# A change to a kernel

A Trainium2 kernel in Tile for eight cores. Each change is traced through the code before it is run; then its result is given, and at the end why.

## The inputs

From the reference program:

~~~python
kernel_name = 'mk_vit_tower_d1_tok_img512_r4_a38f97'
~~~

The reference program's inputs, by name, type and shape, before any split over the cores:

~~~text
x: bfloat16 [128, 64, 64, 3]
L0_tok_conv_w: bfloat16 [16, 16, 15, 128]
L0_tok_conv_b: bfloat16 [128]
L0_tok_gamma: bfloat16 [128]
L0_tok_beta: bfloat16 [128]
L0_tok_dense_w: bfloat16 [128, 128]
L0_tok_dense_b: bfloat16 [128]
L0_attn_wq: bfloat16 [128, 128]
L0_attn_bq: bfloat16 [128]
L0_attn_wk: bfloat16 [128, 128]
L0_attn_bk: bfloat16 [128]
L0_attn_wv: bfloat16 [128, 128]
L0_attn_bv: bfloat16 [128]
L0_attn_wg: bfloat16 [128, 128]
L0_attn_bg: bfloat16 [128]
L0_ffn_gate_w: bfloat16 [64, 128]
L0_ffn_w1: bfloat16 [64, 128, 64]
L0_ffn_w3: bfloat16 [64, 128, 64]
L0_ffn_w2: bfloat16 [64, 64, 128]
L0_ffn_sw1: bfloat16 [128, 128]
L0_ffn_sw3: bfloat16 [128, 128]
L0_ffn_sw2: bfloat16 [128, 128]
~~~

## The kernel

This version passes the check below.

~~~python
import numpy as np
import ml_dtypes
from concourse import bass, mybir
from concourse.libnrt import PhysicalAddress, get_dma_mask_from_physical, logical_to_physical_core_id
BF = mybir.dt.bfloat16
F32 = mybir.dt.float32
I32 = mybir.dt.int32
ACT = mybir.ActivationFunctionType
ALU = mybir.AluOpType
ALL8 = [list(range(8))]
def input_shard_spec():
    return {"x": (("core_a", "core_b", "hbm"), None, None, None)}
ORDER = (
    "MT0 SG0 si0 RC0 S_0 MI0 si1 RT0 DD0 RR0 SC0 cp0 G00 ga3 G01 si2 gb3 mu0 GC0 GC1 cp1 mu2 tp0 cu0 si3 "
    "sa0 mu1 GT0 ga4 ss0 gb4 si4 mu3 ga5 si5 sm0 gb5 cp4 ga6 mu5 gb6 si6 ga7 mu4 gb7 si7 mu6 so0 ga8 gb8 "
    "si8 mu7 ga9 gb9 gt0 si9 ga10 mu8 gb10 si10 ga11 mu9 gb11 gt1 si11 w20 mu10 ga12 cp11 gb12 gt2 ga13 "
    "si12 mu11 gb13 ga14 si13 mu12 w22 si14 w23 gt4 gt9 gb14 cp13 ga15 gb15 gt6 cp14 w25 w24 mu13 cp15 "
    "gt8 w27 mu14 w26 si15 gt10 w28 w29 gt14 w21 gt12 w211 w210 mu15 w212 w213 gt15 w214 w215 "
)
COPY = {0: "CP", 1: "CP", 4: "CP", 11: "CP", 13: "CP", 14: "CV", 15: "CV"}
POOL_GATE = (0, 1, 9, 14)
PAIR = (2, 4, 6, 10, 12)
def _decay():
    j, i = np.arange(128) % 64, np.arange(64)
    same = (j[:, None] // 16) == (i[None, :] // 16)
    rel = j[:, None] % 16 - i[None, :] % 16
    dec = np.zeros((128, 4, 2, 64), np.float32)
    for a in range(4):
        for s in range(2):
            g = 1.0 - 2.0 ** (-5.0 - (2 * a + s))
            dec[:, a, s, :] = np.where(same & (rel >= 0), g ** np.maximum(rel, 0), 0.0) / 4.0
    return dec.reshape(128, 512)
def kernel(tc, ins, outs):
    with tc.manual_schedule(), tc.sbuf_pool(name="main", bufs=1) as pool, tc.psum_pool(name="ps", bufs=1) as ps:
        with tc.sbuf_pool(name="wk", bufs=6) as wk:
            _body(tc, ins, outs, pool, ps, wk)
def _body(tc, ins, outs, pool, ps, wk):
    nc = tc.nc
    out = outs[0]
    before = np.zeros((8, 8), np.float32)
    for r in range(8):
        before[r, :r] = 1.0
    d_dec = nc.inline_tensor(_decay(), "c_dec")
    gt_dram = nc.dram_tensor("gt_scratch", [64, 256], BF)
    d_before = nc.inline_tensor(before.astype(ml_dtypes.bfloat16), "c_before")
    x, cw = ins["x"], ins["L0_tok_conv_w"]
    def sb(shape, dt, name):
        return pool.tile(shape, dt, name=name)
    Xn = sb([128, 8, 192], BF, "Xn")
    Xs = sb([128, 3, 4, 8, 16], BF, "Xs")
    Xh = sb([128, 4, 96], BF, "Xh")
    xT = sb([128, 3, 2, 64, 4], BF, "xT")
    xhT = sb([96, 2, 64, 4], BF, "xhT")
    cwt = sb([128, 2, 1920], BF, "cwt")
    Wh = sb([96, 2, 128], BF, "Wh")
    Whi = sb([128, 2, 384], BF, "Whi")
    Wlo = sb([128, 2, 384], BF, "Wlo")
    wide = sb([128, 384], BF, "wide")
    side = sb([128, 2, 128], BF, "side")
    so = sb([128, 256], BF, "so")
    idf = sb([128, 128], F32, "idf")
    mean_w = sb([128, 128], F32, "mean_w")
    dec = sb([128, 4, 2, 64], F32, "dec")
    cen = sb([128, 128], F32, "cen")
    sq = sb([128, 256], BF, "sq")
    rb = sb([128, 256], F32, "rb")
    mrow = sb([1, 8], BF, "mrow")
    rows = sb([3, 128], BF, "rows")
    brow = sb([1, 688], BF, "brow")
    wq = sb([128, 4, 128], BF, "wq")
    gw = sb([64, 128], BF, "gw")
    dw = sb([128, 128], BF, "dw")
    sw = sb([128, 3, 128], BF, "sw")
    W1 = sb([128, 64, 64], BF, "W1")
    W3 = sb([128, 64, 64], BF, "W3")
    W2 = sb([128, 16, 2, 128], BF, "W2")
    warm = sb([128, 512], BF, "warm")
    wT = sb([128, 560], BF, "wT")
    cols = sb([128, 3], F32, "cols")
    hm = sb([128, 4], F32, "hm")
    hc = sb([128, 2, 128], F32, "hc")
    junk = sb([128, 128], F32, "junk")
    betab = sb([128, 1], BF, "betab")
    A = sb([128, 131], F32, "A")
    B2 = sb([128, 128], F32, "B2")
    yS = sb([128, 256], F32, "yS")
    yQ = sb([128, 256], F32, "yQ")
    h = sb([128, 2, 128], F32, "h")
    hperm = sb([128, 2, 128], F32, "hperm")
    zt = sb([128, 2, 128], F32, "zt")
    zhi = sb([128, 256], BF, "zhi")
    zlo = sb([128, 256], BF, "zlo")
    c32 = sb([128, 256], F32, "c32")
    gw32 = sb([128, 64], F32, "gw32")
    st = sb([128, 64], F32, "st")
    epsc = sb([128, 2], F32, "epsc")
    qT = sb([128, 2, 256], F32, "qT")
    kT = sb([128, 2, 256], F32, "kT")
    v = sb([128, 2, 2, 128], F32, "v")
    sg = sb([128, 256], F32, "sg")
    gT = sb([128, 2, 2, 64], F32, "gT")
    Sm = sb([128, 4, 2, 2, 64], F32, "Sm")
    top = sb([128, 2, 8], F32, "top")
    sel = sb([128, 2, 64], BF, "sel")
    G0 = sb([128, 2, 64], F32, "G0")
    Gc = sb([128, 2, 64], BF, "Gc")
    sm = sb([128, 3, 2, 2], F32, "sm")
    rt = sb([128, 2, 1], F32, "rt")
    sc = sb([128, 2, 2], F32, "sc")
    mine = sb([1, 64], BF, "mine")
    every = sb([1, 8, 64], BF, "every")
    GT = sb([64, 256], BF, "GT")
    cumT = sb([64, 256], F32, "cumT")
    thr = sb([64, 1], F32, "thr")
    H = sb([128, 16, 2, 256], BF, "H")
    Gb = sb([128, 16, 256], BF, "Gb")
    hs = sb([128, 256], BF, "hs")
    res = sb([128, 2, 128], BF, "res")
    allr = [sb([128, 8, 256], BF, f"allr{k}") for k in range(3)]
    idb = wide[:, 128:256]
    strict, ones = so[:, 0:128], so[:, 128:256]
    xf = x[:, :, :, :].rearrange("b r w c -> (b r) (w c)")
    cwr = cw[:, :, :, :].rearrange("(k i) j s d -> (i j) k (s d)", k=2)
    xp = xf.rearrange("(p i) (j e) -> p i j e", i=16, j=4)
    Xh2 = Xh[:].rearrange("(p h) j e -> h p j e", h=2)
    def row_in(eng, dst, name):
        eng.dma_start(out=dst, in_=ins[name][:].rearrange("(o d) -> o d", o=1))
    nc.vector.memset(warm[:], 0.0)
    nc.vector.memset(Xh[:], 0.0)
    nc.sync.dma_start(out=Xn[:], in_=xf.rearrange("(p i) e -> p i e", i=8))
    for s0, s1 in ((0, 3), (3, 4), (4, 5)):
        for k in range(2):
            nc.sync.dma_start(out=cwt[:, k, 384 * s0 : 384 * s1], in_=cwr[:, k, 384 * s0 : 384 * s1])
    for i, n in enumerate(["L0_tok_gamma", "L0_tok_conv_b", "L0_tok_beta"]):
        row_in(nc.scalar, rows[i : i + 1, :], n)
    nc.scalar.preload_act_table_set("natural_log_exp_and_others")
    nc.gpsimd.memset(wide[:], 0.0)
    nc.gpsimd.affine_select(wide[:], wide[:], [[1, 384]], ALU.not_equal, 1.0, base=-128, channel_multiplier=-1)
    nc.gpsimd.dma_start(out=Xh2[0, 1:64, :, 0:48], in_=xp[0:63, 15])
    nc.gpsimd.dma_start(out=Xh2[1, 0:63, :, 0:48], in_=xp[1:64, 0])
    for k in range(2):
        r, s = (0, 3) if k == 0 else (15, 4)
        nc.gpsimd.dma_start(out=Wh[0:48, k, :], in_=cw[r, :, 3 * s : 3 * s + 3, :])
        for q, s, jj in ((48, 1, 0), (72, 2, 15)):
            nc.gpsimd.dma_start(out=Wh[q : q + 24, k, :], in_=cw[8 * k : 8 * k + 8, jj, 3 * s : 3 * s + 3, :])
    nc.gpsimd.memset(so[:], 1.0)
    nc.gpsimd.affine_select(strict, strict, [[1, 128]], ALU.is_gt, 0.0, base=0, channel_multiplier=-1)
    nc.vector.memset(epsc[:, 0:1], 1e-3)
    nc.vector.memset(epsc[:, 1:2], 1e-5)
    wT3 = wT[:, 0:432].rearrange("p (w x) -> p w x", x=144)
    nc.vector.memset(wT3[:, :, 128:144], 0.0)
    nc.vector.memset(brow[:], 0.0)
    nc.vector.memset(mean_w[:], 1.0 / 128)
    nc.vector.memset(A[:, 128:129], 1.0 / 128)
    nc.vector.memset(A[:, 129:130], -1.0 / 128)
    nc.vector.tensor_copy(side[:, 0], wide[:, 129:257])
    nc.vector.tensor_copy(side[:, 1], wide[:, 127:255])
    nc.vector.memset(side[:, 0].rearrange("p (i j) -> p i j", j=16)[:, :, 15], 0.0)
    nc.vector.memset(side[:, 1].rearrange("p (i j) -> p i j", j=16)[:, :, 0], 0.0)
    nc.vector.tensor_copy(idf[:], idb)
    def expert_in(dst, name, c):
        e = slice(16 * c, 16 * c + 16)
        nc.sync.dma_start(out=dst[:, e, :], in_=ins[name][e].rearrange("e d h -> d e h"))
    nc.sync.dma_start(out=dw[:], in_=ins["L0_tok_dense_w"][:, :])
    row_in(nc.sync, brow[:, 560:688], "L0_tok_dense_b")
    for i, n in enumerate(["L0_attn_wq", "L0_attn_wk"]):
        nc.sync.dma_start(out=wq[:, i, :], in_=ins[n][:, :])
    expert_in(W1, "L0_ffn_w1", 0)
    for i, n in enumerate(["L0_attn_wg", "L0_attn_wv"]):
        nc.sync.dma_start(out=wq[:, 2 + i, :], in_=ins[n][:, :])
    nc.sync.dma_start(out=gw[:], in_=ins["L0_ffn_gate_w"][:, :])
    row_in(nc.sync, brow[:, 0:128], "L0_attn_bq")
    row_in(nc.sync, brow[:, 144:272], "L0_attn_bk")
    expert_in(W3, "L0_ffn_w3", 0)
    row_in(nc.sync, brow[:, 432:560], "L0_attn_bv")
    row_in(nc.sync, brow[:, 288:416], "L0_attn_bg")
    expert_in(W1, "L0_ffn_w1", 1)
    nc.sync.dma_start(out=dec[:].rearrange("p a s i -> p (a s i)"), in_=d_dec[:, :])
    expert_in(W3, "L0_ffn_w3", 1)
    for i, n in enumerate(["L0_ffn_sw1", "L0_ffn_sw3", "L0_ffn_sw2"]):
        nc.sync.dma_start(out=sw[:, i, :], in_=ins[n][:, :])
    for c in range(2, 4):
        expert_in(W1, "L0_ffn_w1", c)
        expert_in(W3, "L0_ffn_w3", c)
    for c in range(2):
        nc.sync.dma_start(
            out=W2[:, 8 * c : 8 * c + 8, :, :],
            in_=ins["L0_ffn_w2"][32 * c : 32 * c + 32].rearrange("(q e) (h t) d -> (e h) q t d", e=4, t=2),
        )
    pid = nc.sync.partition_id()
    nc.sync.dma_start(out=mrow[:], in_=d_before[bass.ds(pid, 1), :])
    def heat(dst, n):
        for _ in range(n):
            nc.tensor.matmul(dst, lhsT=warm[:, 0:128], rhs=warm[:], start=True, stop=True, skip_group_check=True)
    heat(ps.tile([128, 512], F32, name="b7")[:], 7)
    def plane(c):
        return Xn[:].rearrange("p i (j w c) -> p c j i w", j=4, c=3)[:, c]
    def edge(w0):
        a = Xn[:, :, w0 : w0 + 3]
        return bass.AP(a.tensor, a.offset, [list(a.ap[0]), [48, 3], [192, 8], [1, 3]])
    nc.vector.tensor_copy(Xs[:, 0], plane(0))
    nc.scalar.copy(Xs[:, 1], plane(1))
    nc.vector.tensor_copy(Xs[:, 2], plane(2))
    nc.vector.tensor_copy(Xh[:, 1:4, 48:72].rearrange("p j (i c) -> p j i c", c=3), edge(45))
    nc.vector.tensor_copy(Xh[:, 0:3, 72:96].rearrange("p j (i c) -> p j i c", c=3), edge(48))
    quad = tc.psum_pool(name="quad", bufs=1)
    ps4 = quad.__enter__()
    cv = [ps4.tile([128, 1024], BF, name=f"c{c}") for c in range(4)]
    def to_cols(dst, c):
        src = cv[c][0 : dst.shape[0], 0:512].rearrange("p (j t h) -> p j t h", j=4, h=2)
        return dst.rearrange("p h t j -> p j t h"), src
    wsum = [ps.tile([128, 384], F32, name=f"b{4 + k}") for k in range(2)]
    def presum(k, kk, s, o, first=False, last=False):
        lhsT = side[:, s - 1] if s in (1, 2) else wide[:, o : o + 128]
        nc.tensor.matmul(
            wsum[k][:], lhsT=lhsT, rhs=cwt[:, kk, 384 * s : 384 * s + 384], start=first, stop=last, skip_group_check=True
        )
    for c in (0, 2, 1):
        for pj in range(4):
            nc.tensor.transpose(cv[c][:, 128 * pj : 128 * pj + 128], Xs[:, c, pj].rearrange("p i w -> p (i w)"), idb)
    for c, copy in ((0, nc.vector.tensor_copy), (1, nc.scalar.copy), (2, nc.vector.tensor_copy)):
        copy(*to_cols(xT[:, c], c))
    for k in range(2):
        presum(k, k, 0, 128, first=True)
        presum(k, k, 1, 0)
        presum(k, k, 2, 0)
    mps = ps.tile([128, 512], F32, name="b7")
    nc.tensor.matmul(mps[:, 0:3], lhsT=rows[:], rhs=idb[0:3, 0:3], start=True, stop=True)
    nc.vector.tensor_copy(cols[:], mps[:, 0:3])
    nc.vector.tensor_copy(betab[:], cols[:, 2:3])
    nc.vector.tensor_scalar(A[:, 0:128], dw[:], cols[:, 0:1], None, op0=ALU.mult)
    for k in range(2):
        presum(k, k, 3, 144)
    presum(0, 1, 3, 16)
    presum(0, 0, 4, 112, last=True)
    presum(1, 1, 4, 112)
    presum(1, 0, 4, 240, last=True)
    for pj in range(4):
        nc.tensor.transpose(cv[3][0:96, 128 * pj : 128 * pj + 128], Xh[:, pj, :], idb)
    nc.tensor.matmul(mps[:, 128:256], lhsT=mean_w[:], rhs=A[:, 0:128], start=True, stop=True)
    for k in range(2):
        nc.scalar.copy(Whi[:, k, :], wsum[k][:])
        nc.vector.tensor_sub(Wlo[:, k, :], wsum[k][:], Whi[:, k, :])
    d, s_ = to_cols(xhT[:], 3)
    nc.scalar.copy(d, s_)
    xhe = xhT[0:48].rearrange("p h (b q) j -> p h b q j", q=4)
    nc.gpsimd.memset(xhe[:, 0, :, 0, :], 0.0)
    nc.gpsimd.memset(xhe[:, 1, :, 3, :], 0.0)
    nc.gpsimd.memset(v[:], 0.0)
    nc.gpsimd.tensor_scalar(cen[:], idf[:], 1.0 / 128, None, op0=ALU.subtract)
    for a in allr:
        nc.gpsimd.memset(a[:], 0.0)
    yps = ps.tile([128, 256], F32, name="b6")
    for w in (Whi, Wlo):
        for k in range(2):
            for c in range(3):
                nc.tensor.matmul(
                    yps[:], lhsT=w[:, k, 128 * c : 128 * c + 128], rhs=xT[:, c, k].rearrange("p t j -> p (t j)"),
                    start=(w is Whi and k + c == 0), stop=False,
                )
        if w is Whi:
            nc.vector.tensor_sub(A[:, 0:128], A[:, 0:128], mps[:, 128:256])
            nc.vector.tensor_reduce(A[:, 130:131], A[:, 0:128], axis=mybir.AxisListType.X, op=ALU.add)
            nc.vector.tensor_scalar(A[:, 130:131], A[:, 130:131], 1.0 / 128, None, op0=ALU.mult)
            nc.vector.tensor_scalar(A[:, 0:128], A[:, 0:128], A[:, 130:131], None, op0=ALU.subtract)
    for k in range(2):
        nc.tensor.matmul(yps[:], lhsT=Wh[:, k, :], rhs=xhT[:, k].rearrange("p t j -> p (t j)"), start=False, stop=(k == 1))
    for i in range(2):
        r = slice(128 * i, 128 * i + 128)
        nc.vector.tensor_scalar(yS[:, r], yps[:, r], cols[:, 1:2], None, op0=ALU.add)
        nc.scalar.activation(yQ[:, r], yS[:, r], ACT.Square)
    nc.tensor.matmul(mps[:, 256:384], lhsT=betab[:].to_broadcast([128, 128]), rhs=dw[:], start=True, stop=False)
    nc.tensor.matmul(mps[:, 256:384], lhsT=ones[0:1, :], rhs=brow[:, 560:688], start=False, stop=True)
    U = ps.tile([128, 2, 132], F32, name="b4")
    E2 = ps.tile([128, 2], F32, name="b5")
    for i in range(2):
        nc.tensor.matmul(U[:, i, 0:131], lhsT=yS[:, 128 * i : 128 * i + 128], rhs=A[:], start=True, stop=True)
    nc.vector.tensor_copy(B2[:], mps[:, 256:384])
    for i in range(2):
        nc.vector.tensor_scalar(st[:, i : i + 1], U[:, i, 128:129], U[:, i, 129:130], 1e-3, op0=ALU.mult, op1=ALU.add)
    nc.vector.tensor_reduce(hm[:, 0:1], B2[:], axis=mybir.AxisListType.X, op=ALU.add)
    nc.vector.tensor_scalar(hm[:, 0:1], hm[:, 0:1], 1.0 / 128, None, op0=ALU.mult)
    nc.vector.tensor_scalar(B2[:], B2[:], hm[:, 0:1], None, op0=ALU.subtract)
    for i in range(2):
        nc.tensor.matmul(E2[:, i : i + 1], lhsT=yQ[:, 128 * i : 128 * i + 128], rhs=mean_w[:, 0:1], start=True, stop=True)
    for i in range(2):
        nc.scalar.activation(st[:, 4 + i : 5 + i], E2[:, i : i + 1], ACT.Ln, bias=st[:, i : i + 1])
    nc.scalar.activation(st[:, 6:8], st[:, 4:6], ACT.Exp, scale=-0.5)
    for i in range(4):
        nc.tensor.transpose(cv[3 * (i < 3)][:, 512 + 128 * (i % 3) : 640 + 128 * (i % 3)], wq[:, i, :], idb)
    nc.tensor.transpose(cv[0][:, 640:704], gw[:], idb[0:64, 0:64])
    for i in range(2):
        nc.vector.scalar_tensor_tensor(hc[:, i, :], U[:, i, 0:128], st[:, 6 + i : 7 + i], B2[:], op0=ALU.mult, op1=ALU.add)
    heat(ps.tile([128, 512], F32, name="b6")[:], 6)
    def mm(o, l, r, start=False, stop=False):
        nc.tensor.matmul(o, lhsT=l, rhs=r, start=start, stop=stop, skip_group_check=True)
    qps = ps.tile([128, 2, 256], F32, name="b7")
    kps = ps.tile([128, 2, 256], F32, name="b4")
    zps1 = [ps.tile([128, 128], F32, name=n)[:] for n in ("b5", "b6")]
    o1 = ones[0:1, :]
    ob = o1.rearrange("p (a n) -> p a n", a=1).to_broadcast([1, 2, 128])
    qkg = [(0, qps), (144, kps)]
    def halves(p):
        return p.rearrange("p (a n) -> p a n", a=2)
    def bias_rows(grp):
        for o, dst in grp:
            for s in range(2):
                mm(halves(dst[:, s, :]), brow[:, o + 16 * s : o + 16 * s + 128], ob, start=(s == 0))
    bias_rows(qkg[0:1])
    nc.scalar.activation(junk[:], hc[:, 0, :], ACT.Square, accum_out=st[:, 8:9])
    nc.vector.scalar_tensor_tensor(zt[:, 1, :], hc[:, 1, :], 1.0, hc[:, 1, :], op0=ALU.mult, op1=ALU.mult, accum_out=st[:, 9:10])
    for i in range(2):
        nc.vector.tensor_scalar(hm[:, 2 + i : 3 + i], U[:, i, 130:131], st[:, 6 + i : 7 + i], hm[:, 0:1], op0=ALU.mult, op1=ALU.add)
    nc.scalar.activation(st[:, 10:12], st[:, 8:10], ACT.Ln, scale=1.0 / 128, bias=epsc[:, 1:2])
    nc.scalar.activation(st[:, 12:14], st[:, 10:12], ACT.Exp, scale=-0.5)
    nc.scalar.copy(wT[:, 432:560], cv[0][:, 512:640])
    nc.scalar.copy(gw32[:], cv[0][:, 640:704])
    for i in range(2):
        nc.vector.tensor_scalar(zt[:, i, :], hc[:, i, :], st[:, 12 + i : 13 + i], None, op0=ALU.mult)
        nc.tensor.transpose(zps1[i], zt[:, i, :], idf[:])
    bias_rows(qkg[1:2])
    nc.vector.tensor_copy(wT3[:, :, 0:128], cv[3][:, 512:896].rearrange("p (w x) -> p w x", x=128))
    for i in range(2):
        r = slice(128 * i, 128 * i + 128)
        if i == 0:
            nc.scalar.copy(zhi[:, r], zps1[i])
        else:
            nc.vector.tensor_copy(zhi[:, r], zps1[i])
    for i in range(2):
        r = slice(128 * i, 128 * i + 128)
        nc.vector.tensor_sub(zlo[:, r], zps1[i], zhi[:, r])
    for i in range(2):
        nc.vector.tensor_scalar(h[:, i, :], hc[:, i, :], hm[:, 2 + i : 3 + i], None, op0=ALU.add)
    for k in range(2):
        for i in range(2):
            nc.sync.dma_start(out=hperm[64 * k : 64 * k + 64, i, :], in_=h[i::2, k, :])
    def project(o, dst, z):
        for s in range(2):
            mm(dst[:, s, :], wT[:, o + 16 * s : o + 16 * s + 128], z[:], stop=(z is zlo))
    for z in (zhi, zlo):
        for o, dst in reversed(qkg):
            project(o, dst, z)
    gps = ps.tile([128, 256], F32, name="b6")
    vps = ps.tile([128, 2, 128], F32, name="b5")
    mm(halves(gps[:]), brow[:, 288:416], ob, start=True)
    for z in (zhi, zlo):
        mm(gps[:], wT[:, 288:416], z[:], stop=(z is zlo))
    for i in range(2):
        mm(vps[:, i, :], o1, brow[:, 432:560], start=(i == 0))
    for z in (zhi, zlo):
        for i in range(2):
            mm(vps[:, i, :], z[:, 128 * i : 128 * i + 128], wT[:, 432:560], stop=(z is zlo))
    nc.vector.tensor_copy(kT[:], kps[:])
    nc.scalar.copy(qT[:], qps[:])
    nc.scalar.activation(sg[:], gps[:], ACT.Exp, scale=-1.0)
    nc.scalar.activation(sg[:], sg[:], ACT.Ln, bias=1.0)
    quad.__exit__(None, None, None)
    quad = tc.psum_pool(name="quad1", bufs=1)
    ps4 = quad.__enter__()
    Sp = ps4.tile([128, 4, 512], F32, name="S4")
    for i in range(2):
        for s in range(2):
            for g in range(2):
                for a in range(4):
                    r = slice(128 * i + 64 * g, 128 * i + 64 * g + 64)
                    c = 128 * i + 64 * s
                    nc.tensor.matmul(
                        Sp[64 * g : 64 * g + 64, a, c : c + 64],
                        lhsT=kT[32 * a : 32 * a + 16, s, r], rhs=qT[32 * a : 32 * a + 16, s, r],
                        start=True, stop=True, tile_position=(32 * a, 64 * g),
                    )
    nc.scalar.activation(sg[:], sg[:], ACT.Exp, scale=-1.0)
    for k in range(2):
        vin = vps[:].rearrange("p i (a s d) -> p i a s d", s=2, d=16)[:, :, :, k, :]
        nc.scalar.copy(v[:, :, k, :].rearrange("p i (a s d) -> p i a s d", s=2, d=16)[:, :, :, k, :], vin)
    for i in range(2):
        nc.vector.tensor_mul(Sm[:, :, i], Sp[:, :, 128 * i : 128 * i + 128].rearrange("p a (s t) -> p a s t", s=2), dec[:])
    nc.vector.tensor_mul(sg[:], sg[:], gps[:])
    heat(ps.tile([128, 512], F32, name="b7")[:], 1)
    cT = ps.tile([128, 256], F32, name="b5")
    for i in range(2):
        mm(cT[:, 128 * i : 128 * i + 128], hc[:, i, :], idf[:], start=(i == 0))
    O = [ps.tile([128, 2, 64], F32, name=n) for n in ("b7", "b4")]
    for i in range(2):
        for a in range(4):
            for s in range(2):
                for g in range(2):
                    r = slice(64 * g, 64 * g + 64)
                    nc.tensor.matmul(
                        O[g][32 * a : 32 * a + 32, i, :], lhsT=v[r, i, s, 32 * a : 32 * a + 32], rhs=Sm[r, a, i, s, :],
                        start=(s == 0), stop=(s == 1), tile_position=(64 * g, 32 * a),
                    )
    sgv = sg[:].rearrange("p (i g t) -> p i g t", i=2, g=2)
    for g in range(2):
        nc.vector.tensor_mul(gT[:, :, g, :], sgv[:, :, g, :], O[g][:])
    cg = cT[:].rearrange("p (i g t) -> p i g t", i=2, g=2)
    for g in range(2):
        mm(cg[:, :, g, :], cen[:], gT[:, :, g, :], stop=(g == 1))
    quad.__exit__(None, None, None)
    quad = tc.psum_pool(name="quad2", bufs=1)
    ps1 = quad.__enter__()
    Zt = ps1.tile([128, 512], F32, name="r0")
    Lt = ps1.tile([128, 322], F32, name="r1")
    oacc = Zt[:, 0:256].rearrange("p (i d) -> p i d", i=2)
    cps = Zt[0:64, 256:512]
    L = Lt[:, 0:128].rearrange("p (i e) -> p i e", i=2)
    cnt = Lt[0:1, 128:192]
    gtp = Lt[0:64, 192:320].bitcast(BF)
    off = Lt[0:64, 320:321]
    varb = ps.tile([128, 256], F32, name="b7")
    rtok = ps1.tile([128, 2], F32, name="r3")
    def residual(i):
        mm(oacc[:, i, :], gT[:].rearrange("p i g t -> p (i g t)")[:, i:256:2], idf[:], start=(i == 0))
    nc.scalar.activation(sq[:], cT[:], ACT.Square)
    residual(0)
    mm(varb[:], ones, sq[:], start=True, stop=True)
    nc.vector.tensor_copy(c32[:], cT[:])
    nc.scalar.activation(rb[:], varb[:], ACT.Ln, scale=1.0 / 128, bias=epsc[:, 1:2])
    nc.scalar.activation(rb[:], rb[:], ACT.Exp, scale=-0.5)
    nc.scalar.activation(st[:, 32:33], rb[:, 0:1], ACT.Silu)
    residual(1)
    for i in range(2):
        mm(L[:, i, :], c32[:, 128 * i : 128 * i + 128], gw32[:], start=(i == 0), stop=True)
    for i in range(2):
        mm(rtok[:, i : i + 1], rb[0:1, 128 * i : 128 * i + 128], idf[0:1, 0:1], start=(i == 0), stop=True)
    m, mt, s = sm[:, 0], sm[:, 1], sm[:, 2]
    nc.vector.tensor_mul(zhi[:], c32[:], rb[:])
    for i in range(2):
        nc.vector.max(top[:, i, :], L[:, i, :])
    nc.vector.tensor_scalar(sel[:, 0, :], L[:, 0, :], top[:, 0, 1:2], None, op0=ALU.is_ge)
    nc.vector.tensor_scalar(sel[:, 1, :], L[:, 1, :], top[:, 1, 1:2], None, op0=ALU.is_ge)
    for i in range(2):
        nc.vector.tensor_scalar(m[:, i, :], top[:, i, 0:2], rtok[:, i : i + 1], 1e37, op0=ALU.mult, op1=ALU.min)
    ab = {}
    ring = [((ps, "b4"), (ps, "b6")), ((ps1, "r2"), (ps1, "r3")), ((ps, "b5"), (ps, "b7"))]
    def slot(k, i):
        if i == 0:
            ring.append(ring.pop(0))
            ab[k] = [None, None, ring[-1]]
        p, n = ab[k][2][i]
        ab[k][i] = p.tile([128, 2, 256], F32, name=n)
        return ab[k][i]
    def up(q, i):
        o = slot(q, i)
        for t in range(2):
            l = (W1, W3)[i][:, 4 * q : 4 * q + 4, :].rearrange("d e h -> d (e h)")[:, t:256:2]
            nc.tensor.matmul(o[:, t, :], lhsT=l, rhs=zhi[:], start=True, stop=True)
    def gemm(q):
        up(q, 0)
        up(q, 1)
    bs = {}
    def task(k, q):
        if k in ("ga", "gb"):
            up(q, k == "gb")
        elif k == "si":
            nc.scalar.activation(H[:, q], ab[q][0][:], ACT.Silu)
        elif k == "cp":
            bs[q] = wk.tile([128, 2, 256], BF, name="bs")
            nc.scalar.copy(bs[q][:], ab[q][1][:])
        elif k == "mu":
            eng = nc.gpsimd if COPY.get(q) == "CP" else nc.vector
            eng.tensor_mul(H[:, q], H[:, q], bs[q][:] if q in COPY else ab[q][1][:])
        elif k == "gt":
            eng = nc.gpsimd if q in POOL_GATE else nc.vector
            n = 2 if q in PAIR else 1
            g = Gb[:, q : q + n, :].rearrange("p q (o t) -> p q o t", o=1).to_broadcast([128, n, 2, 256])
            eng.tensor_mul(H[:, q : q + n], H[:, q : q + n], g)
        elif k == "w2":
            for t in range(2):
                for i in range(2):
                    mm(oacc[:, i, :], H[:, q, t, i:256:2], W2[:, q, t, :], stop=True)
        elif k == "sa":
            for t in range(2):
                nc.tensor.matmul(slot("s", t)[:, 0, :], lhsT=sw[:, t, :], rhs=zhi[:], start=True, stop=True)
        elif k == "ss":
            nc.scalar.activation(hs[:], ab["s"][0][:, 0, :], ACT.Silu)
        elif k == "sm":
            nc.vector.tensor_mul(hs[:], hs[:], ab["s"][1][:, 0, :])
        elif k == "so":
            for i in range(2):
                mm(oacc[:, i, :], hs[:, i:256:2], sw[:, 2, :])
        elif k == "SG":
            nc.scalar.activation(s, m, ACT.Silu)
        elif k == "MT":
            nc.vector.tensor_scalar(mt, m, 2e-30, None, op0=ALU.add)
        elif k == "RC":
            nc.vector.reciprocal(mt, mt)
        elif k == "S_":
            nc.vector.scalar_tensor_tensor(s, s, 1e-30, mt, op0=ALU.add, op1=ALU.mult)
        elif k == "RT":
            nc.vector.scalar_tensor_tensor(rt[:], s[:, :, 0:1], 1e-20, s[:, :, 1:2], op0=ALU.add, op1=ALU.add)
        elif k == "RR":
            nc.vector.reciprocal(rt[:], rt[:])
        elif k == "DD":
            nc.vector.tensor_sub(s[:, :, 0], s[:, :, 0], s[:, :, 1])
        elif k == "SC":
            nc.vector.scalar_tensor_tensor(sc[:], s, 2.5, rt[:].to_broadcast([128, 2, 2]), op0=ALU.mult, op1=ALU.mult)
        elif k == "G0":
            nc.vector.tensor_scalar(G0[:, q, :], L[:, q, :], top[:, q, 0:1], sc[:, q, 0:1], op0=ALU.is_ge, op1=ALU.mult)
        elif k == "GC":
            nc.vector.scalar_tensor_tensor(
                Gc[:, q, :], sel[:, q, :], sc[:, q, 1:2], G0[:, q, :], op0=ALU.mult, op1=ALU.add
            )
        elif k == "MI":
            nc.vector.tensor_copy(mine[:], cnt)
            with tc.collective(replica_groups=ALL8, shared_outs=[every[:]], sems=1) as cc:
                (recv,) = cc.sems
                cc.remote_dma_broadcast_einops(every[:], mine[:], remote_sem=recv, repeat="R p f -> S p R f")
                cc.wait_inc(recv, 16, acquire=[every[:]])
        elif k == "cu":
            nc.scalar.copy(cumT[:], cps)
        elif k == "tp":
            for r in range(8):
                mm(off, every[:, r, :], mrow[:, r : r + 1], start=(r == 0), stop=(r == 7))
            for i in range(2):
                nc.tensor.transpose(gtp[:, 128 * i : 128 * i + 128], Gc[:, i, :], idb)
        elif k == "GT":
            nc.vector.tensor_scalar(thr[:], off, -1.0, 255.5, op0=ALU.mult, op1=ALU.add)
            nc.vector.scalar_tensor_tensor(GT[:], cumT[:], thr[:, 0:1], gtp, op0=ALU.is_lt, op1=ALU.mult)
            nc.sync.dma_start(out=gt_dram[:, :], in_=GT[:])
            for p in range(4):
                g4 = GT[4 * p : 4 * p + 4, :].rearrange("e (o t) -> e o t", o=1)
                nc.sync.dma_start(out=Gb[:, p, :], in_=g4.to_broadcast([4, 32, 256]))
            for q0 in (4, 10):
                for e in range(4):
                    nc.sync.dma_start(
                        out=Gb[32 * e : 32 * e + 32, q0 : q0 + 6, :],
                        in_=gt_dram[4 * q0 : 4 * q0 + 24, :]
                        .rearrange("(q e) t -> e q t", e=4)[e : e + 1]
                        .to_broadcast([32, 6, 256]),
                    )
    gemm(0)
    gemm(1)
    for i in range(2):
        mm(cnt, ones[:, 0:1], sel[:, i, :], start=(i == 0), stop=(i == 1))
    mm(cps, sel[:, 0, :], so[:])
    mm(cps[:, 128:256], sel[:, 1, :], strict, stop=True)
    gemm(2)
    for w in ORDER.split():
        task(w[:2], int(w[2:]))
    nc.vector.tensor_add(res[:], oacc, hperm[:])
    part = [slice(0, 48), slice(48, 88), slice(88, 128)]
    n = len(part)
    with tc.collective(replica_groups=ALL8, shared_outs=[a[:] for a in allr], sems=n) as cc:
        for arm in tc.SwitchCoreId([mybir.EngineType.Pool], n=256):
            rank = arm.logical % 8
            phys = [
                logical_to_physical_core_id(arm.logical - rank + r, arm.node_id_4, trn_type="TRN2") for r in range(8)
            ]
            masks = [get_dma_mask_from_physical(p, phys[0]) for p in phys]
            to = PhysicalAddress.from_phys(phys[0])
            for k in range(n):
                cc.remote_dma(
                    allr[k][part[k], rank, :], res[part[k]].rearrange("p a b -> p (a b)"),
                    remote_sem=cc.sems[k], pid=to.pnc, routing_id=to.rid, dma_engine_mask=masks[rank],
                )
            for k in range(n if rank == 0 else 0):
                cc.wait_inc(cc.sems[k], sum(bin(m).count("1") for m in masks), acquire=[allr[k][part[k]]])
    orow = out[:, :, :].rearrange("b t d -> (b t) d").rearrange("(r p h) d -> p r (h d)", h=2, p=128)
    for k in range(n):
        (nc.sync, nc.scalar)[k % 2].dma_start(out=orow[part[k]], in_=allr[k][part[k]])
    quad.__exit__(None, None, None)
~~~

## The check

Each version is built for the chip and then run in the instruction-level simulator with its race detector on. The run must end, and the outputs must be finite and agree with the reference within bounds. A version can fail by a data race, a semaphore race, a deadlock, NaN or inf, wrong values, a read of memory that it has not written, or a refusal by the build. The simulator fills memory that was never written with NaN and refuses most reads of bytes that still belong to an earlier tile. Tile gives a tile its slot at its first write; tiles of one tag take their slots in the order in which the code first writes them, while other ready work may be reordered; a deadlock over slots is found when the kernel is built.

## Change 1, to the kernel above

~~~diff
--- before.py
+++ after.py
@@ -21,15 +21,15 @@
 POOL_GATE = (0, 1, 9, 14)
 PAIR = (2, 4, 6, 10, 12)
 def _decay():
-    j, i = np.arange(128) % 64, np.arange(64)
+    j, i = np.arange(128) % 32, np.arange(32)
     same = (j[:, None] // 16) == (i[None, :] // 16)
     rel = j[:, None] % 16 - i[None, :] % 16
-    dec = np.zeros((128, 4, 2, 64), np.float32)
+    dec = np.zeros((128, 4, 2, 32), np.float32)
     for a in range(4):
         for s in range(2):
             g = 1.0 - 2.0 ** (-5.0 - (2 * a + s))
             dec[:, a, s, :] = np.where(same & (rel >= 0), g ** np.maximum(rel, 0), 0.0) / 4.0
-    return dec.reshape(128, 512)
+    return dec.reshape(128, 256)
 def kernel(tc, ins, outs):
     with tc.manual_schedule(), tc.sbuf_pool(name="main", bufs=1) as pool, tc.psum_pool(name="ps", bufs=1) as ps:
         with tc.sbuf_pool(name="wk", bufs=6) as wk:
@@ -60,7 +60,7 @@
     so = sb([128, 256], BF, "so")
     idf = sb([128, 128], F32, "idf")
     mean_w = sb([128, 128], F32, "mean_w")
-    dec = sb([128, 4, 2, 64], F32, "dec")
+    dec = sb([128, 4, 2, 32], F32, "dec")
     cen = sb([128, 128], F32, "cen")
     sq = sb([128, 256], BF, "sq")
     rb = sb([128, 256], F32, "rb")
@@ -99,7 +99,7 @@
     v = sb([128, 2, 2, 128], F32, "v")
     sg = sb([128, 256], F32, "sg")
     gT = sb([128, 2, 2, 64], F32, "gT")
-    Sm = sb([128, 4, 2, 2, 64], F32, "Sm")
+    Sm = sb([128, 4, 2, 2, 32], F32, "Sm")
     top = sb([128, 2, 8], F32, "top")
     sel = sb([128, 2, 64], BF, "sel")
     G0 = sb([128, 2, 64], F32, "G0")
@@ -360,21 +360,21 @@
     Sp = ps4.tile([128, 4, 512], F32, name="S4")
     for i in range(2):
         for s in range(2):
-            for g in range(2):
+            for g in range(4):
                 for a in range(4):
-                    r = slice(128 * i + 64 * g, 128 * i + 64 * g + 64)
-                    c = 128 * i + 64 * s
+                    r = slice(128 * i + 32 * g, 128 * i + 32 * g + 32)
+                    c = 64 * i + 32 * s
                     nc.tensor.matmul(
-                        Sp[64 * g : 64 * g + 64, a, c : c + 64],
+                        Sp[32 * g : 32 * g + 32, a, c : c + 32],
                         lhsT=kT[32 * a : 32 * a + 16, s, r], rhs=qT[32 * a : 32 * a + 16, s, r],
-                        start=True, stop=True, tile_position=(32 * a, 64 * g),
+                        start=True, stop=True, tile_position=(32 * a, 32 * g),
                     )
     nc.scalar.activation(sg[:], sg[:], ACT.Exp, scale=-1.0)
     for k in range(2):
         vin = vps[:].rearrange("p i (a s d) -> p i a s d", s=2, d=16)[:, :, :, k, :]
         nc.scalar.copy(v[:, :, k, :].rearrange("p i (a s d) -> p i a s d", s=2, d=16)[:, :, :, k, :], vin)
     for i in range(2):
-        nc.vector.tensor_mul(Sm[:, :, i], Sp[:, :, 128 * i : 128 * i + 128].rearrange("p a (s t) -> p a s t", s=2), dec[:])
+        nc.vector.tensor_mul(Sm[:, :, i], Sp[:, :, 64 * i : 64 * i + 64].rearrange("p a (s t) -> p a s t", s=2), dec[:])
     nc.vector.tensor_mul(sg[:], sg[:], gps[:])
     heat(ps.tile([128, 512], F32, name="b7")[:], 1)
     cT = ps.tile([128, 256], F32, name="b5")
@@ -384,11 +384,12 @@
     for i in range(2):
         for a in range(4):
             for s in range(2):
-                for g in range(2):
-                    r = slice(64 * g, 64 * g + 64)
+                for g in range(4):
+                    r = slice(32 * g, 32 * g + 32)
                     nc.tensor.matmul(
-                        O[g][32 * a : 32 * a + 32, i, :], lhsT=v[r, i, s, 32 * a : 32 * a + 32], rhs=Sm[r, a, i, s, :],
-                        start=(s == 0), stop=(s == 1), tile_position=(64 * g, 32 * a),
+                        O[g // 2][32 * a : 32 * a + 32, i, 32 * (g % 2) : 32 * (g % 2) + 32],
+                        lhsT=v[r, i, s, 32 * a : 32 * a + 32], rhs=Sm[r, a, i, s, :],
+                        start=(i + g % 2 + s == 0), stop=(s == 1), skip_group_check=True, tile_position=(32 * g, 32 * a),
                     )
     sgv = sg[:].rearrange("p (i g t) -> p i g t", i=2, g=2)
     for g in range(2):
~~~

### Trace

1. The hunks in order.
 - `_decay`: period 64 becomes 32, array [128,4,2,32], returned as [128,256].
 - `dec`: SBUF tile [128,4,2,32] F32.
 - `Sm`: SBUF tile [128,4,2,2,32] F32.
 - Score loop: g runs over 4, `r` is 32 wide, `c = 64 * i + 32 * s`, output `Sp[32 * g : 32 * g + 32, a, c : c + 32]`, position (32a, 32g); touches the four banks of "S4".
 - The `tensor_mul` into `Sm` reads Sp columns 64i to 64i+63.
 - `O` loop: g runs over 4, K = 32, output `O[g // 2][32a.., i, 32 * (g % 2)..]` in tags "b7" and "b4", start only for `i + g % 2 + s == 0`, `skip_group_check=True`, position (32g, 32a).

2. Decay table. `np.arange(128) % 32` gives j for partition p, and the 32 columns give i. `same` compares j//16 with i//16, so two 16-blocks sit on the diagonal. `dec[:, a, s, :]` takes a [128,32] array; reshape 4·2·32 = 256. The load `out=dec[:].rearrange("p a s i -> p (a s i)"), in_=d_dec[:, :]` is [128,256] on both sides. The old 64-wide table was zero outside 16-blocks, so dropping cross-32 entries removes only zeros. Shapes and arithmetic agree.

3. Score matmuls, operands. First trip, i=s=g=a=0: lhsT `kT[0:16, 0, 0:32]`, K=16, M=32; rhs `qT[0:16, 0, 0:32]`, N=32; output partitions 0-31, bank 0, columns 0-31, position (0,0). Middle trip, i=0, s=1, g=2, a=1: kT partitions 32-47, tokens 64-95; output partitions 64-95, bank 1, columns 32-63, position (32,64). Last, i=s=1, g=a=3: kT partitions 96-111, tokens 224-255; output 96-127, bank 3, columns 96-127, position (96,96). Start partitions equal the tile positions. Partition 96 was already an operand start with a=3. All are legal.

4. Do score matmuls of different row tiles share a bank? The row tile is 32a and `Sp` is [128,4,512] F32, so index a is one whole 2 KiB bank. Row tile 0 writes only bank 0, row tile 96 only bank 3. Different g within one a are different column tiles on different quadrants. Each is start and stop alone, so clearing the bits of a quadrant loses no partial sum. No collision arises here.

5. Does the mask read unwritten Sp? For i=0 columns 0-63 are read, for i=1 columns 64-127. The writes cover c in {0, 32, 64, 96}, each 32 wide, on four partition groups and four banks. Every byte is written. Source [128,4,2,32], `dec` [128,4,2,32] and `Sm[:, :, i]` [128,4,2,32] agree. Only one input, Sp, is in PSUM.

6. `O` operands. g=3, a=2, i=1, s=0: lhsT `v[96:128, 1, 0, 64:96]`, K=32, M=32; rhs `Sm[96:128, 2, 1, 0, :]`, N=32; output `O[1][64:96, 1, 32:64]`, position (96,64). The token order fits: g=3 is tokens 96-127 of half i, and O[1] columns 32-63 are tokens 96-127. The consumer `gT[:, :, g, :]` takes 64 columns from O[g]. Values are placed correctly.

7. Are the accumulate bits right with fewer starts? For O[0], quadrant a=0: (i=0,s=0,g=0) starts and clears the bank on that quadrant. (s=0,g=1) finds columns 32-63 clear and overwrites. s=1, g=0 and g=1 add. For i=1, s=0 both column ranges 64-127 are clear and are overwritten, then s=1 adds. O[1] behaves alike, since g=2 has g%2 = 0 and starts. Each a clears its own quadrant first. Had the g=1 matmul started too, it would have wiped g=0's bits before s=1; the new condition avoids that. The accumulation logic holds if the writes land one after another.

8. Do they land one after another? The row tile is now 32g, but the bank is chosen by g // 2. With i=0, a=0, s=0 the issue order is:
 - g=0: position (0,0), O[0], tag "b7", partitions 0-31, columns 0-31.
 - g=1: position (32,0), O[0], tag "b7", partitions 0-31, columns 32-63.
 - g=2: position (64,0), O[1], tag "b4".
 - g=3: position (96,0), O[1], tag "b4".
 The first two are neighbours on the tensor queue, use disjoint row groups 0-31 and 32-63, and write one bank in one quadrant. Before the change the position was (64g, 32a) and the output O[g], so each row tile had its own bank.

9. Does anything order that pair? Both are TensorE instructions, so no cross-engine semaphore stands between them; the loop has no wait. The Trainium skill's PSUM page says that different row tiles cannot access the same bank at the same time, that software must synchronise them, and that two such writes into one bank and quadrant raise a collision, with silently wrong sums for very few columns. Its TensorE page says that matmuls on different row groups start about 4 ns apart and run concurrently. That page also states that matmuls start and complete in program order, but in-order completion does not stop the two streams from overlapping in the array. Tile's bank tracking gives two TensorE instructions queue order only, row tiles being the named exception.

10. Could the data dependencies separate them? g=0 and g=1 both read `v` and `Sm[.., i, ..]`, ready from the same `tensor_mul` on all 128 partitions, so both are ready together. The columns are disjoint, so there is no write-after-write overlap either. The same pair recurs for all 4 a, both s and both i, and likewise g=2 with g=3 in "b4". Last trip: i=1, a=3, s=1, g=3 at (96,96) follows g=2 at (64,96) into O[1], partitions 96-127. The suspicion stays open on every trip.

11. Remaining places. `heat` on "b7" and the old `kps` in "b4" precede O under the same tags as before; release is per tile. SBUF shrinks, so no space question arises. The `cg` accumulation reads `gT` unchanged.

12. Weighing: values, shapes and written bits all close. What remains is the pairing of row tiles 0 and 32 in "b7" and 64 and 96 in "b4", unordered, in one bank and quadrant, on every schedule. Forecast: a PSUM bank conflict reported at the first `O` pair; the residual doubt is whether the detector times two TensorE row tiles against each other.

Verdict before the run: it fails with a data race (chance of passing: 16 in 100).

### Result

The version failed with a data race.

~~~text
concourse.bass_interp.WorkerRaceCondition: Worker process crashed during simulation: 1 (exit code 1), 2 (exit code 1), 3 (exit code 1), 4 (exit code 1), 5 (exit code 1), 6 (exit code 1), 7 (exit code 1), 8 (exit code 1)
Worker 1 raised bass_rust.PsumBankConflict: PSUM bank conflict (core 0): PE WRITE(b7_504) and the earlier PE WRITE(b7_504) both use PSUM bank 0, partitions 0-31, and nothing orders them: the earlier instruction is PE instruction #244 and engine PE is only synchronized with PE instructions through #241. PSUM collision: two Tensor Engine matmuls from different row tiles (stationary operands at SBUF partitions 0 and 32, tiling mode 32x32) write the same PSUM bank quadrant (partitions 0-31 and 0-31) without ordering. The PE array runs different row tiles of one tiling mode concurrently; on trn2 th [cut]
Prior Instruction I-506 :  PE Matmult wait:S[PE_88]>=156 out=[dt.float32@b7_504_set:[[128, 32], [1, 32]]] in=[dt.float32@Sm_158_set:[[512, 32], [1, 32]], dt.float32@v_155_set:[[512, 32], [1, 32]]] start_tensor_calc=True stop_tensor_calc=False tile_size=(32, 32) tile_position=(0, 0)  layer=timed_kernel
Current Instruction I-507 :  PE Matmult out=[dt.float32@b7_504_set+32:[[128, 32], [1, 32]]] in=[dt.float32@Sm_158_set+16384:[[512, 32], [1, 32]], dt.float32@v_155_set+16384:[[512, 32], [1, 32]]] start_tensor_calc=False stop_tensor_calc=False tile_size=(32, 32) tile_position=(32, 0)  layer=timed_kernel
Prior Instruction Traceback:
File "kernel.py", line 36, in kernel
_body(tc, ins, outs, pool, ps, wk)
File "kernel.py", line 389, in _body
nc.tensor.matmul(
~~~

## Trying a fix

Steps 8 and 9 found this fault: I-506 at tile_position (0, 0) and I-507 at (32, 0) both write b7_504, bank 0, partitions 0-31, because `O[g // 2]` pairs row tiles. Each row tile needs its own bank; "S4" offers four, bank g already belonging to row tile 32g.

~~~diff
--- before.py
+++ after.py
@@ -381,5 +381,5 @@
     for i in range(2):
         mm(cT[:, 128 * i : 128 * i + 128], hc[:, i, :], idf[:], start=(i == 0))
-    O = [ps.tile([128, 2, 64], F32, name=n) for n in ("b7", "b4")]
+    O = Sp[:, :, 128:192].rearrange("p g (i t) -> p g i t", i=2)
     for i in range(2):
         for a in range(4):
@@ -388,11 +388,15 @@
                     r = slice(32 * g, 32 * g + 32)
                     nc.tensor.matmul(
-                        O[g // 2][32 * a : 32 * a + 32, i, 32 * (g % 2) : 32 * (g % 2) + 32],
+                        O[32 * a : 32 * a + 32, g, i, :],
                         lhsT=v[r, i, s, 32 * a : 32 * a + 32], rhs=Sm[r, a, i, s, :],
-                        start=(i + g % 2 + s == 0), stop=(s == 1), skip_group_check=True, tile_position=(32 * g, 32 * a),
+                        start=(s == 0), stop=(s == 1), tile_position=(32 * g, 32 * a),
                     )
     sgv = sg[:].rearrange("p (i g t) -> p i g t", i=2, g=2)
     for g in range(2):
-        nc.vector.tensor_mul(gT[:, :, g, :], sgv[:, :, g, :], O[g][:])
+        nc.vector.tensor_mul(
+            gT[:, :, g, :].rearrange("p i (k t) -> p i k t", k=2),
+            sgv[:, :, g, :].rearrange("p i (k t) -> p i k t", k=2),
+            O[:, 2 * g : 2 * g + 2].rearrange("p k i t -> p i k t"),
+        )
     cg = cT[:].rearrange("p (i g t) -> p i g t", i=2, g=2)
     for g in range(2):
~~~

Row tile 32g now writes only bank g of `Sp`, columns 128-191, clear of the scores in 0-127. The `Sm` products read those scores first, so starting the `O` groups loses nothing. Each group closes before the next starts in its bank and quadrant, and no bank is added. The new risks are the permuted four-dimensional view in the `gT` product and the longer life of "S4" before "quad2"; both look sound. Chance of passing: 87 in 100.

The patched version passed the check.

The pass confirms the cure: with row tile 32g alone on bank g, no two row tiles share a bank and quadrant, though the patched version was not run on a chip. The change's 32-wide blocks stay. What it gives up is an overlap: the i=0 `O` matmuls now write banks that the second `Sm` product reads, so they wait for it. The restored `start=(s == 0)` and the `gT` views were not tested alone.

## Why change 1 failed

The deciding rule is in the Trainium skill's PSUM page: different row tiles may not write one bank × quadrant at once, and software must order them. Before the change `O[g]` with `tile_position=(64 * g, 32 * a)` gave each row tile its own bank. A chip would be harmed too: that page reports error 1004 for such writes at four or more fp32 columns per matmul, and here there are 32 (not run on a chip).

The trace in hindsight. The forecast was right, by the right cause. Steps 8 and 9 decided it. The result names the first pair and settles the doubt in step 12 whether the detector compares two TensorE row tiles. The pair 64 and 96 in "b4" has the same form but was not reached; the patched version separates it as well. Its pass bears out the 32-wide decay table, the score blocks and the operand slices of steps 2 to 6. Step 7's start condition was never tested, since the patched version replaces it with `start=(s == 0)`.

To carry over. When a change splits a matmul's contraction into more row tiles, list (row tile, bank, quadrant) for the matmuls that can be in flight together: two of one tiling mode from different row tiles that write one bank and quadrant have to be separated, for example by separate banks or by a wait or an explicit drain between them, since queue order on TensorE does not separate them. Separate banks are the cure used here, not the only one that the rule allows.
